# Quantised graph convolution block with normalised adjacency propagation and residual sums

A Trainium2 kernel in raw Bass, and a series of changes to it. Each change is traced through the code, then its result is given.

The kernel normalises and quantises 16 row tiles of x, multiplies them by a quantised weight, quantises the result again and aggregates it over the adjacency in three column chunks, adding x. A second normalisation feeds a product with the symmetrised, degree-scaled adjacency and a further adjacency product, each in two chunks, before the last residual sum. Sync streams adjacency tiles through four-slot rings, the scalar engine makes rounded high parts, the vector engine makes low residuals and does the clipping and rounding, gpsimd takes the powers, and the tensor engine accumulates into eight PSUM banks. Nothing is scheduled automatically: every cross-engine order, and most same-engine ones, is a semaphore count that the code raises and waits for.

## The inputs

The reference program's inputs, by name, type and shape:

~~~text
x: float32 [2048, 512]
adj: float32 [2048, 2048]
L0_gnn_adj_scaling_factor: float32 []
L0_gnn_weight: float32 [512, 512]
L0_gnn_wgt_alpha: float32 []
L0_gnn_act_alpha: float32 []
L0_gnn_act_alpha2: float32 []
~~~

## The kernel

This version passes the check below.

~~~python
from contextlib import ExitStack
import concourse.bass as bass
from concourse import mybir
F32 = mybir.dt.float32
F32R = mybir.dt.float32r
BF16 = mybir.dt.bfloat16
ALU = mybir.AluOpType
ACT = mybir.ActivationFunctionType
AX_X = mybir.AxisListType.X
P = 128
ACT_LEVELS = 15.0
WGT_LEVELS = 7.0
MAGIC = 1.5 * 2.0 ** 23
TINY = 2.0 ** -126
EPS = 1e-5
RING = 4
CHUNKS = [(0, 6), (6, 5), (11, 5), (0, 8), (8, 8), (0, 8), (8, 8)]
LAYER = [1, 1, 1, 2, 2, 3, 3]
BANKS = 8
def quantised_gnn_block(nc, x, adj, adj_t, weight, scalars, out):
    N, D = x.shape
    T = N // P
    KC = D // P
    QT = T // 4
    HALF = KC // 2
    WIDE = max(n for _, n in CHUNKS) * P
    tiles_before = [sum(n for _, n in CHUNKS[:c]) for c in range(len(CHUNKS))]
    x_rows = x.rearrange("(t p) d -> t p d", p=P)
    out_rows = out.rearrange("(t p) d -> t p d", p=P)
    adj_rows = adj.rearrange("(t p) i -> t p i", p=P)
    adj_t_rows = adj_t.rearrange("(t p) i -> t p i", p=P)
    with ExitStack() as ctx:
        def sb(name, shape, dt=F32):
            return ctx.enter_context(nc.sbuf_tensor(name, shape, dt))
        def sem(name):
            return ctx.enter_context(nc.semaphore(name))
        x_sb = sb("x_sb", [P, T, D])
        moving = sb("moving", [P, 3 * T // 2, 2, D], F32R)
        stage_t = sb("stage_t", [P, RING, WIDE])
        stage_a = sb("stage_a", [P, RING, WIDE])
        w_hi = sb("w_hi", [P, 2, WIDE], F32R)
        w_lo = sb("w_lo", [P, 2, WIDE], F32R)
        wgt = sb("wgt", [P, KC, D])
        wgt_q = sb("wgt_q", [P, KC, D], BF16)
        y0 = sb("y0", [P, 2, D])
        z_full = y0
        xq = sb("xq", [P, 2, D], BF16)
        xq_t = sb("xq_t", [P, 2, KC, P], BF16)
        sup = sb("sup", [P, 2, D])
        ident = sb("ident", [P, P], BF16)
        two_i = sb("two_i", [P, 3, P])
        mean_w = sb("mean_w", [P, P])
        par = sb("par", [P, 4])
        rec = sb("rec", [P, 4])
        cst = sb("cst", [P, 8])
        wst = sb("wst", [P, KC, 6])
        wmv = sb("wmv", [P, 8])
        bn0 = sb("bn0", [P, RING, 6])
        mv0 = sb("mv0", [P, RING, 2])
        rstd0 = sb("rstd0", [P, RING])
        bias0 = sb("bias0", [P, RING])
        eps_col = sb("eps_col", [P, 1])
        zero_col = sb("zero_col", [P, 1])
        mean_rstd0 = sb("mean_rstd0", [P, RING])
        eps0 = sb("eps0", [P, RING])
        eps1 = sb("eps1", [P, 2])
        minus_half = sb("minus_half", [P, T])
        bn1 = sb("bn1", [P, 2, 6])
        mv1 = sb("mv1", [P, 2, 2])
        mean1 = sb("mean1", [P, T])
        rstd1 = sb("rstd1", [P, T])
        parts = sb("parts", [P, 6, T])
        deg_sum = sb("deg_sum", [P, T])
        deg = sb("deg", [P, T])
        deg_safe = sb("deg_safe", [P, T])
        root = sb("root", [P, T])
        mask = sb("mask", [P, T])
        dinv = sb("dinv", [P, T])
        half_dinv = sb("half_dinv", [P, T])
        z_scale = sb("z_scale", [P, T])
        z_bias = sb("z_bias", [P, T])
        bank = ctx.enter_context(nc.psum_tensor("bank", [P, BANKS, D], F32))
        turned = bank[:, 6, :].bitcast(BF16)
        support = bank[:, 7, :]
        filler = two_i[:].rearrange("p b c -> p (b c)").bitcast(BF16)[:, 0:D]
        x_loaded = [sem(f"x_loaded{i}") for i in range(RING)]
        t_loaded = [sem(f"t_loaded{i}") for i in range(RING)]
        a_loaded = [sem(f"a_loaded{i}") for i in range(RING)]
        wgt_loaded = [sem(f"wgt_loaded{i}") for i in range(KC)]
        par_loaded, stored, stored_odd = sem("par_loaded"), sem("stored"), sem("stored_odd")
        ident_zero, ident_ready, ones_ready, columns_ready, cst_done = (
            sem(s) for s in ("ident_zero", "ident_ready", "ones_ready", "columns_ready", "cst_done"))
        wgt_stat, wgt_avg, wgt_rstd = sem("wgt_stat"), sem("wgt_avg"), sem("wgt_rstd")
        wgt_centred, wgt_centred_act, wgt_scaled, wgt_clipped, wgt_done, wgt_done_act = (
            sem(s) for s in ("wgt_centred", "wgt_centred_act", "wgt_scaled", "wgt_clipped", "wgt_done",
                             "wgt_done_act"))
        aggregates = sem("aggregates")
        bn0_done, mv0_done, eps0_done, rstd0_done, prod0_done, norm0_ready = (
            sem(s) for s in ("bn0_done", "mv0_done", "eps0_done", "rstd0_done", "prod0_done", "norm0_ready"))
        y_ready, y_clipped, xq_ready = sem("y_ready"), sem("y_clipped"), sem("xq_ready")
        turned_ready, xq_t_ready, support_done, sup_ready, sup_clipped, q_ready = (
            sem(s) for s in ("turned_ready", "xq_t_ready", "support_done", "sup_ready", "sup_clipped", "q_ready"))
        hi_ready, lo_ready, weights_used = sem("hi_ready"), sem("lo_ready"), sem("weights_used")
        rows_summed = sem("rows_summed")
        sym_added, sym_ready = sem("sym_added"), sem("sym_ready")
        tile_done, tile_read = sem("tile_done"), sem("tile_read")
        bn1_done, mv1_done, eps1_done, norm1_done = (sem(s) for s in ("bn1_done", "mv1_done", "eps1_done", "norm1_done"))
        deg_summed, deg_ready, deg_root, deg_done, halved = (
            sem(s) for s in ("deg_summed", "deg_ready", "deg_root", "deg_done", "halved"))
        z_scaled, scale_done = sem("z_scaled"), sem("scale_done")
        z_full_ready, z_hi_ready, z_ready, u_hi_ready = (
            sem(s) for s in ("z_full_ready", "z_hi_ready", "z_ready", "u_hi_ready"))
        block = ctx.enter_context(nc.Block())
        def ahead(n, j, by):
            return n + (j + by) // 4, (j + by) % 4
        def u_pair(k):
            return k
        def z_pair(k):
            return T // 2 + k
        q_all = moving[:, T:T + T // 2, :, :].rearrange("p a h d -> p (a h) d")
        def store(eng, t, signal):
            eng.wait_ge(tile_read, 2 * T + t + 1)
            eng.dma_start(out_rows[t], x_sb[:, t, :]).then_inc(signal, 16)
        @block.sync
        def _(sp):
            def load_x(n, j):
                if not isinstance(n, int) or n > 0:
                    sp.wait_ge(x_loaded[j], 16 * n)
                sp.dma_start(x_sb[:, 4 * n + j, :], x_rows[4 * n + j]).then_inc(x_loaded[j], 16)
            def load_step(c, n, j):
                first, tiles = CHUNKS[c]
                cols = slice(first * P, (first + tiles) * P)
                g = T * c + 4 * n + j
                if c > 0 or not isinstance(n, int) or n > 0:
                    sp.wait_ge(lo_ready, g - RING + 1)
                    if LAYER[c] == 1 or (c == 3 and isinstance(n, int)):
                        sp.wait_ge(rows_summed, g - RING + 1)
                sp.dma_start(stage_t[:, j, :tiles * P], adj_t_rows[4 * n + j][:, cols]).then_inc(t_loaded[j], 16)
                if LAYER[c] < 3:
                    sp.dma_start(stage_a[:, j, :tiles * P], adj_rows[4 * n + j][:, cols]).then_inc(a_loaded[j], 16)
            sp.dma_start(par[:], scalars).then_inc(par_loaded, 16)
            for i in range(KC):
                sp.dma_start(wgt[:, i, :], weight[i * P:(i + 1) * P, :]).then_inc(wgt_loaded[i], 16)
            for j in range(4):
                load_x(0, j)
            for j in range(4):
                load_step(0, 0, j)
                load_x(1, j)
            for j in range(4):
                load_x(2, j)
            load_x(3, 0)
            load_x(3, 1)
            load_step(0, 1, 0)
            load_x(3, 2)
            load_step(0, 1, 1)
            load_x(3, 3)
            load_step(0, 1, 2)
            load_step(0, 1, 3)
            with sp.Fori(2, QT) as n:
                for j in range(4):
                    load_step(0, n, j)
            for c in range(1, len(CHUNKS)):
                for j in range(4 if c == 3 else 0):
                    load_step(c, 0, j)
                with sp.Fori(1 if c == 3 else 0, QT) as n:
                    for j in range(4):
                        load_step(c, n, j)
            with sp.Fori(0, T // 2) as t:
                store(sp, t, stored)
            for t in range(T // 2, T, 2):
                store(sp, t, stored)
            sp.wait_ge(stored, 16 * (T // 2 + T // 4))
        @block.gpsimd
        def _(pool):
            nc.gpsimd.memset(mean_w[:], 1.0 / P).then_inc(ones_ready, 1)
            nc.gpsimd.memset(minus_half[:], -0.5).then_inc(columns_ready, 1)
            nc.gpsimd.memset(eps_col[:], EPS).then_inc(columns_ready, 1)
            nc.gpsimd.memset(zero_col[:], 0.0).then_inc(columns_ready, 1)
            nc.gpsimd.memset(ident[:], 0.0).then_inc(ident_zero, 1)
            nc.gpsimd.memset(two_i[:], 0.0).then_inc(ident_zero, 1)
            pool.wait_ge(ident_zero, 2)
            for diagonal, value in ((ident[:], 1.0), (two_i[:, 0, :], 2.0)):
                nc.gpsimd.affine_select(out=diagonal, in_=diagonal, compare_op=ALU.not_equal, fill=value, base=0,
                                        pattern=[[-1, P]], channel_multiplier=1).then_inc(ident_ready, 1)
            def norm_x(n, j):
                t = 4 * n + j
                pool.wait_ge(mv0_done, t + 1)
                if not isinstance(n, int) or n > 0:
                    pool.wait_ge(y_ready, t - RING + 1)
                nc.gpsimd.tensor_tensor(eps0[:, j:j + 1], mv0[:, j, 1:2], eps_col[:], ALU.add).then_inc(eps0_done, 1)
                pool.wait_ge(eps0_done, t + 1)
                nc.gpsimd.tensor_tensor(rstd0[:, j:j + 1], eps0[:, j:j + 1], minus_half[:, 0:1],
                                        ALU.pow).then_inc(rstd0_done, 1)
                pool.wait_ge(rstd0_done, t + 1)
                nc.gpsimd.tensor_tensor(mean_rstd0[:, j:j + 1], mv0[:, j, 0:1], rstd0[:, j:j + 1],
                                        ALU.mult).then_inc(prod0_done, 1)
                pool.wait_ge(prod0_done, t + 1)
                nc.gpsimd.tensor_tensor(bias0[:, j:j + 1], zero_col[:], mean_rstd0[:, j:j + 1],
                                        ALU.subtract).then_inc(norm0_ready, 1)
            def norm_x1(t, b):
                pool.wait_ge(mv1_done, t + 1)
                nc.gpsimd.tensor_copy(mean1[:, t:t + 1], mv1[:, b, 0:1]).then_inc(eps1_done, 1)
                nc.gpsimd.tensor_tensor(eps1[:, b:b + 1], mv1[:, b, 1:2], eps_col[:], ALU.add).then_inc(eps1_done, 1)
                pool.wait_ge(eps1_done, 2 * t + 2)
                nc.gpsimd.tensor_tensor(rstd1[:, t:t + 1], eps1[:, b:b + 1], minus_half[:, 0:1],
                                        ALU.pow).then_inc(norm1_done, 1)
            pool.wait_ge(columns_ready, 3)
            norm_x(0, 0)
            pool.wait_ge(wgt_stat, KC + 5)
            nc.gpsimd.tensor_tensor(wmv[:, 6:7], wmv[:, 5:6], minus_half[:, 0:1], ALU.pow).then_inc(wgt_rstd, 1)
            for j in range(1, 4):
                norm_x(0, j)
            with pool.Fori(1, QT) as n:
                for j in range(4):
                    norm_x(n, j)
            def root_degrees(b):
                pool.wait_ge(deg_ready, 2 * b + 2)
                nc.gpsimd.tensor_tensor(root[:, 4 * b:4 * b + 4], deg_safe[:, 4 * b:4 * b + 4], minus_half[:, 0:4],
                                        ALU.pow).then_inc(deg_root, 1)
            for t in range(8):
                norm_x1(t, t % 2)
            root_degrees(0)
            for t in range(8, 11):
                norm_x1(t, t % 2)
            for b in range(1, 4):
                root_degrees(b)
            for t in range(11, T):
                norm_x1(t, t % 2)
        @block.scalar
        def _(act):
            def normalise_x(n, j):
                t = 4 * n + j
                act.wait_ge(norm0_ready, t + 1)
                if not isinstance(n, int) or t >= 2:
                    act.wait_ge(xq_ready, t - 1)
                nc.scalar.activation(y0[:, j % 2, :], x_sb[:, t, :], ACT.Relu, scale=rstd0[:, j:j + 1],
                                     bias=bias0[:, j:j + 1]).then_inc(y_ready, 1)
            def copy_turned(n, j):
                t = 4 * n + j
                act.wait_ge(turned_ready, t + 1)
                if not isinstance(n, int) or t >= 2:
                    act.wait_ge(support_done, t - 1)
                nc.scalar.activation(xq_t[:, j % 2, :, :].rearrange("p c r -> p (c r)"), turned[:, 0:D],
                                     ACT.Copy).then_inc(xq_t_ready, 1)
            def relu_support(n, j):
                t = 4 * n + j
                act.wait_ge(support_done, t + 1)
                if not isinstance(n, int) or t >= 2:
                    act.wait_ge(q_ready, t - 1)
                nc.scalar.activation(sup[:, j % 2, :], support, ACT.Relu, scale=cst[:, 1:2]).then_inc(sup_ready, 1)
            def split_hi(c, n, j):
                tiles = CHUNKS[c][1]
                g = T * c + 4 * n + j
                if LAYER[c] == 2:
                    act.wait_ge(sym_ready, g - 3 * T + 1)
                else:
                    act.wait_ge(t_loaded[j], 16 * (QT * c + n + 1))
                if not isinstance(n, int) or n > 0 or j >= 2:
                    act.wait_ge(weights_used, (T - 1) * c + 4 * n + j - 1)
                elif c > 0 and j == 0:
                    act.wait_ge(weights_used, (T - 1) * c)
                elif c > 0:
                    act.wait_ge(tile_done, tiles_before[c])
                sums = {"accum_out": parts[:, c, bass.ds(4 * n + j, 1)]} if LAYER[c] == 1 else {}
                nc.scalar.activation(w_hi[:, j % 2, :tiles * P], stage_t[:, j, :tiles * P], ACT.Copy,
                                     **sums).then_inc(hi_ready, 1)
            def sum_rows(c, n, j):
                tiles = CHUNKS[c][1]
                act.wait_ge(a_loaded[j], 16 * (QT * c + n + 1))
                nc.scalar.activation(stage_a[:, j, :tiles * P], stage_a[:, j, :tiles * P], ACT.Copy,
                                     accum_out=parts[:, 3 + c, bass.ds(4 * n + j, 1)]).then_inc(rows_summed, 1)
            def full_z(n, j):
                t = 4 * n + j
                if not isinstance(n, int) or t >= 2:
                    act.wait_ge(z_ready, t - 1)
                nc.scalar.activation(z_full[:, j % 2, :], x_sb[:, t, :], ACT.Relu, scale=z_scale[:, bass.ds(t, 1)],
                                     bias=z_bias[:, bass.ds(t, 1)]).then_inc(z_full_ready, 1)
                act.wait_ge(z_full_ready, t + 1)
                nc.scalar.activation(moving[:, z_pair(t), 0, :], z_full[:, j % 2, :], ACT.Copy).then_inc(z_hi_ready, 1)
            def hi_u(t):
                act.wait_ge(tile_done, T + t + 1)
                nc.scalar.activation(moving[:, u_pair(t), 0, :], bank[:, t % BANKS, :], ACT.Copy,
                                     scale=half_dinv[:, t:t + 1]).then_inc(u_hi_ready, 1)
            def slot0(n, j):
                static = isinstance(n, int)
                s = 4 * n + j if static else None
                split_hi_here = not static or s + 1 < T
                if split_hi_here:
                    split_hi(0, *ahead(n, j, 1))
                    relu_support(*ahead(n, j, 1))
                if not static or s + 5 < T:
                    normalise_x(*ahead(n, j, 5))
                if split_hi_here:
                    sum_rows(0, *ahead(n, j, 1))
            act.wait_ge(wgt_stat, KC + 2)
            nc.scalar.activation(wgt[:, :HALF, :], wgt[:, :HALF, :], ACT.Identity,
                                 bias=wmv[:, 2:3]).then_inc(wgt_centred_act, 1)
            normalise_x(0, 0)
            normalise_x(0, 1)
            copy_turned(0, 0)
            act.wait_ge(wgt_clipped, 1)
            nc.scalar.activation(wgt_q[:, :HALF, :], wgt[:, :HALF, :], ACT.Copy, bias=-MAGIC).then_inc(wgt_done_act, 1)
            split_hi(0, 0, 0)
            split_hi(0, 0, 1)
            act.wait_ge(cst_done, 5)
            relu_support(0, 0)
            copy_turned(0, 1)
            normalise_x(0, 2)
            relu_support(0, 1)
            copy_turned(0, 2)
            normalise_x(0, 3)
            sum_rows(0, 0, 0)
            normalise_x(1, 0)
            sum_rows(0, 0, 1)
            normalise_x(1, 1)
            with act.Fori(0, 2) as n:
                for j in range(4):
                    slot0(*ahead(n, j, 1))
            for s in range(9, T):
                slot0(s // 4, s % 4)
            split_hi(1, 0, 0)
            split_hi(1, 0, 1)
            sum_rows(1, 0, 0)
            sum_rows(1, 0, 1)
            for j in range(2, 4):
                split_hi(1, 0, j)
                sum_rows(1, 0, j)
            with act.Fori(1, QT) as n:
                for j in range(4):
                    split_hi(1, n, j)
                    sum_rows(1, n, j)
            split_hi(2, 0, 0)
            split_hi(2, 0, 1)
            sum_rows(2, 0, 0)
            sum_rows(2, 0, 1)
            for j in range(2, 4):
                split_hi(2, 0, j)
                sum_rows(2, 0, j)
            with act.Fori(1, 2) as n:
                for j in range(4):
                    split_hi(2, n, j)
                    sum_rows(2, n, j)
            for k in range(8, T):
                split_hi(2, k // 4, k % 4)
                sum_rows(2, k // 4, k % 4)
                if k == 8:
                    act.wait_ge(z_scaled, 1)
                if k % 2 == 0:
                    full_z(0, k // 2 - 4)
            for k in range(T):
                split_hi(3, k // 4, k % 4)
                if k in (0, 4, 7):
                    act.wait_ge(z_scaled, {0: 2, 4: 3, 7: 4}[k])
                if k + 4 < T:
                    full_z(*ahead(0, k, 4))
            for c in range(4, 7):
                for j in range(4):
                    split_hi(c, 0, j)
                    if c < 6 and j == 0:
                        for t in range(8 * (c - 4), 8 * (c - 3)):
                            hi_u(t)
                with act.Fori(1, QT) as n:
                    for j in range(4):
                        split_hi(c, n, j)
            for t in range(T // 2 + 1, T, 2):
                store(act, t, stored_odd)
            act.wait_ge(stored_odd, 16 * T // 4)
        @block.vector
        def _(dve):
            def moments_x(n, j):
                dve.wait_ge(x_loaded[j], 16 * (n + 1))
                nc.vector.bn_stats(bn0[:, j, :], x_sb[:, 4 * n + j, :]).then_inc(bn0_done, 1)
            def aggregate_x(n, j):
                t = 4 * n + j
                if not isinstance(n, int) or n > 0:
                    dve.wait_ge(norm0_ready, t - RING + 1)
                dve.wait_ge(bn0_done, t + 1)
                dve.sem_inc(aggregates, 1)
                nc.vector.bn_aggr(mv0[:, j, :], bn0[:, j, :]).then_inc(mv0_done, 1)
            def stats_x(n, j):
                moments_x(n, j)
                aggregate_x(n, j)
            def clip_x(n, j):
                t = 4 * n + j
                dve.wait_ge(y_ready, t + 1)
                nc.vector.tensor_scalar(y0[:, j % 2, :], y0[:, j % 2, :], cst[:, 0:1], ACT_LEVELS, ALU.mult,
                                        ALU.min).then_inc(y_clipped, 1)
            def round_x(n, j):
                t = 4 * n + j
                if not isinstance(n, int) or t >= 2:
                    dve.wait_ge(turned_ready, t - 1)
                dve.wait_ge(y_clipped, t + 1)
                nc.vector.tensor_scalar(xq[:, j % 2, :], y0[:, j % 2, :], MAGIC, MAGIC, ALU.add,
                                        ALU.subtract).then_inc(xq_ready, 1)
            def clip_support(n, j):
                dve.wait_ge(sup_ready, 4 * n + j + 1)
                nc.vector.tensor_scalar(sup[:, j % 2, :], sup[:, j % 2, :], cst[:, 2:3], ACT_LEVELS, ALU.mult,
                                        ALU.min).then_inc(sup_clipped, 1)
            def round_support(n, j):
                t = 4 * n + j
                dve.wait_ge(sup_clipped, t + 1)
                nc.vector.tensor_scalar(q_all[:, t, :], sup[:, j % 2, :], MAGIC, MAGIC, ALU.add,
                                        ALU.subtract).then_inc(q_ready, 1)
            def quantise_x(n, j):
                clip_x(n, j)
                round_x(n, j)
            def quantise_support(n, j):
                clip_support(n, j)
                round_support(n, j)
            def copy_turned(n, j):
                t = 4 * n + j
                dve.wait_ge(turned_ready, t + 1)
                dve.wait_ge(support_done, t - 1)
                nc.vector.tensor_copy(xq_t[:, j % 2, :, :].rearrange("p c r -> p (c r)"),
                                      turned[:, 0:D]).then_inc(xq_t_ready, 1)
            def split_lo(c, n, j):
                cols = CHUNKS[c][1] * P
                dve.wait_ge(hi_ready, T * c + 4 * n + j + 1)
                nc.vector.tensor_tensor(w_lo[:, j % 2, :cols], stage_t[:, j, :cols], w_hi[:, j % 2, :cols].bitcast(F32),
                                        ALU.subtract).then_inc(lo_ready, 1)
            def symmetrise(c, n, j):
                k = 4 * n + j
                done = T * (c - 3) + k + 1
                dve.wait_ge(t_loaded[j], 16 * (QT * c + n + 1))
                dve.wait_ge(a_loaded[j], 16 * (QT * c + n + 1))
                nc.vector.tensor_tensor(stage_t[:, j, :], stage_t[:, j, :], stage_a[:, j, :],
                                        ALU.add).then_inc(sym_added, 1)
                dve.wait_ge(sym_added, done)
                block_at = bass.ds((4 * (n % 2) + j) * P, P)
                which = n // 2 if c == 3 else 1 - n // 2
                nc.vector.tensor_tensor(stage_t[:, j, block_at], stage_t[:, j, block_at], two_i[:, which, :],
                                        ALU.add).then_inc(sym_ready, 1)
            def add_x(t):
                dve.wait_ge(tile_done, t + 1)
                nc.vector.scalar_tensor_tensor(out=x_sb[:, t, :], in0=bank[:, t % BANKS, :], scalar=cst[:, 3:4],
                                               in1=x_sb[:, t, :], op0=ALU.mult, op1=ALU.add).then_inc(tile_read, 1)
            def stats_x1(t, b):
                dve.wait_ge(tile_read, t + 1)
                nc.vector.bn_stats(bn1[:, b, :], x_sb[:, t, :]).then_inc(bn1_done, 1)
                if not isinstance(t, int) or t >= 2:
                    dve.wait_ge(norm1_done, t - 1)
                dve.wait_ge(bn1_done, t + 1)
                dve.sem_inc(aggregates, 1)
                nc.vector.bn_aggr(mv1[:, b, :], bn1[:, b, :]).then_inc(mv1_done, 1)
            def scale_z(first, end, batch):
                dve.wait_ge(norm1_done, end)
                nc.vector.tensor_tensor(z_scale[:, first:end], rstd1[:, first:end], dinv[:, first:end],
                                        ALU.mult).then_inc(scale_done, 1)
                dve.wait_ge(scale_done, batch)
                nc.vector.scalar_tensor_tensor(out=z_bias[:, first:end], in0=mean1[:, first:end], scalar=-1.0,
                                               in1=z_scale[:, first:end], op0=ALU.mult,
                                               op1=ALU.mult).then_inc(z_scaled, 1)
            def split_z(n, j):
                t = 4 * n + j
                dve.wait_ge(z_hi_ready, t + 1)
                nc.vector.tensor_tensor(moving[:, z_pair(t), 1, :], z_full[:, j % 2, :],
                                        moving[:, z_pair(t), 0, :].bitcast(F32), ALU.subtract).then_inc(z_ready, 1)
            def lo_u(t):
                dve.wait_ge(u_hi_ready, t + 1)
                nc.vector.scalar_tensor_tensor(out=moving[:, u_pair(t), 1, :], in0=bank[:, t % BANKS, :],
                                               scalar=half_dinv[:, t:t + 1],
                                               in1=moving[:, u_pair(t), 0, :].bitcast(F32), op0=ALU.mult,
                                               op1=ALU.subtract).then_inc(tile_read, 1)
            def add_x1(t):
                dve.wait_ge(tile_done, 2 * T + t + 1)
                nc.vector.tensor_tensor(x_sb[:, t, :], bank[:, t % BANKS, :], x_sb[:, t, :],
                                        ALU.add).then_inc(tile_read, 1)
            dve.wait_ge(par_loaded, 16)
            nc.vector.reciprocal(rec[:], par[:]).then_inc(cst_done, 1)
            dve.wait_ge(cst_done, 1)
            nc.vector.tensor_scalar(cst[:, 0:1], rec[:, 2:3], ACT_LEVELS, None, ALU.mult).then_inc(cst_done, 1)
            nc.vector.tensor_scalar(cst[:, 1:2], par[:, 2:3], par[:, 1:2], 1.0 / (ACT_LEVELS * WGT_LEVELS), ALU.mult,
                                    ALU.mult).then_inc(cst_done, 1)
            nc.vector.tensor_scalar(cst[:, 2:3], rec[:, 3:4], ACT_LEVELS, None, ALU.mult).then_inc(cst_done, 1)
            nc.vector.tensor_scalar(cst[:, 4:5], rec[:, 1:2], WGT_LEVELS, None, ALU.mult).then_inc(cst_done, 1)
            nc.vector.tensor_scalar(cst[:, 5:6], rec[:, 0:1], par[:, 0:1], par[:, 3:4], ALU.mult,
                                    ALU.mult).then_inc(cst_done, 1)
            dve.wait_ge(cst_done, 6)
            nc.vector.tensor_scalar(cst[:, 3:4], cst[:, 5:6], 1.0 / ACT_LEVELS, None, ALU.mult).then_inc(cst_done, 1)
            for i in range(KC):
                dve.wait_ge(wgt_loaded[i], 16)
                nc.vector.bn_stats(wst[:, i, :], wgt[:, i, :]).then_inc(wgt_stat, 1)
            dve.wait_ge(wgt_stat, KC)
            nc.vector.bn_aggr(wmv[:, 0:2], wst[:]).then_inc(wgt_stat, 1)
            stats_x(0, 0)
            dve.wait_ge(wgt_avg, 1)
            nc.vector.tensor_scalar(wmv[:, 2:3], bank[:, 0, 0:1], -1.0, None, ALU.mult).then_inc(wgt_stat, 1)
            dve.wait_ge(wgt_stat, KC + 2)
            nc.vector.tensor_tensor(wmv[:, 3:4], wmv[:, 0:1], wmv[:, 2:3], ALU.add).then_inc(wgt_stat, 1)
            dve.wait_ge(wgt_stat, KC + 3)
            nc.vector.scalar_tensor_tensor(out=wmv[:, 4:5], in0=wmv[:, 3:4], scalar=wmv[:, 3:4], in1=wmv[:, 1:2],
                                           op0=ALU.mult, op1=ALU.add).then_inc(wgt_stat, 1)
            stats_x(0, 1)
            dve.wait_ge(wgt_avg, 2)
            nc.vector.tensor_scalar(wmv[:, 5:6], bank[:, 1, 0:1], D * D / (D * D - 1.0), None,
                                    ALU.mult).then_inc(wgt_stat, 1)
            nc.vector.tensor_scalar(wgt[:, HALF:, :], wgt[:, HALF:, :], wmv[:, 2:3], None,
                                    ALU.add).then_inc(wgt_centred, 1)
            dve.wait_ge(wgt_rstd, 1)
            nc.vector.tensor_tensor(wmv[:, 7:8], wmv[:, 6:7], cst[:, 4:5], ALU.mult).then_inc(wgt_stat, 1)
            clip_x(0, 0)
            dve.wait_ge(wgt_stat, KC + 6)
            dve.wait_ge(wgt_centred_act, 1)
            nc.vector.tensor_scalar(wgt[:, :HALF, :], wgt[:, :HALF, :], wmv[:, 7:8], MAGIC, ALU.mult,
                                    ALU.add).then_inc(wgt_scaled, 1)
            round_x(0, 0)
            dve.wait_ge(wgt_centred, 1)
            nc.vector.tensor_scalar(wgt[:, HALF:, :], wgt[:, HALF:, :], wmv[:, 7:8], MAGIC, ALU.mult,
                                    ALU.add).then_inc(wgt_scaled, 1)
            for i, part in enumerate((slice(0, HALF), slice(HALF, KC))):
                dve.wait_ge(wgt_scaled, i + 1)
                nc.vector.tensor_scalar(wgt[:, part, :], wgt[:, part, :], MAGIC + WGT_LEVELS, MAGIC - WGT_LEVELS,
                                        ALU.min, ALU.max).then_inc(wgt_clipped, 1)
            dve.wait_ge(wgt_clipped, 2)
            nc.vector.tensor_scalar(wgt_q[:, HALF:, :], wgt[:, HALF:, :], MAGIC, None,
                                    ALU.subtract).then_inc(wgt_done, 1)
            def slot0(n, j):
                static = isinstance(n, int)
                s = 4 * n + j if static else None
                if not static or s + 1 < T:
                    split_lo(0, *ahead(n, j, 1))
                if not static or s + 2 < T:
                    copy_turned(*ahead(n, j, 2))
                if not static or s + 1 < T:
                    clip_support(*ahead(n, j, 1))
                if not static or s + 6 < T:
                    moments_x(*ahead(n, j, 6))
                if not static or s + 1 < T:
                    round_support(*ahead(n, j, 1))
                if not static or s + 4 < T:
                    clip_x(*ahead(n, j, 4))
                if not static or s + 6 < T:
                    aggregate_x(*ahead(n, j, 6))
                if not static or s + 4 < T:
                    round_x(*ahead(n, j, 4))
            quantise_x(0, 1)
            stats_x(0, 2)
            split_lo(0, 0, 0)
            quantise_support(0, 0)
            stats_x(0, 3)
            quantise_x(0, 2)
            stats_x(1, 0)
            quantise_support(0, 1)
            split_lo(0, 0, 1)
            quantise_x(0, 3)
            stats_x(1, 1)
            stats_x(1, 2)
            quantise_x(1, 0)
            with dve.Fori(0, 2) as n:
                for j in range(4):
                    slot0(*ahead(n, j, 1))
            for s in range(9, T):
                slot0(s // 4, s % 4)
            split_lo(1, 0, 0)
            for t in range(0, 3):
                add_x(t)
            split_lo(1, 0, 1)
            for t in range(3, 5):
                add_x(t)
            split_lo(1, 0, 2)
            add_x(5)
            split_lo(1, 0, 3)
            for j in range(4):
                split_lo(1, 1, j)
                if j % 2:
                    stats_x1(j // 2, j // 2)
            with dve.Fori(2, QT) as n:
                for j in range(4):
                    split_lo(1, n, j)
                    if j % 2:
                        stats_x1(2 * n - 2 + j // 2, j // 2)
            def degrees(b):
                at = slice(4 * b, 4 * b + 4)
                dve.wait_ge(hi_ready, 2 * T + 4 * b + 4)
                dve.wait_ge(rows_summed, 2 * T + 4 * b + 4)
                nc.vector.tensor_reduce(deg_sum[:, at], parts[:, :, at].rearrange("p s t -> p t s"), AX_X,
                                        ALU.add).then_inc(deg_summed, 1)
                dve.wait_ge(deg_summed, 2 * b + 1)
                nc.vector.tensor_scalar(deg[:, at], deg_sum[:, at], 0.5, 1.0, ALU.mult, ALU.add).then_inc(deg_summed, 1)
                dve.wait_ge(deg_summed, 2 * b + 2)
                nc.vector.tensor_scalar(mask[:, at], deg[:, at], 0.0, None, ALU.is_gt).then_inc(deg_ready, 1)
                nc.vector.tensor_scalar(deg_safe[:, at], deg[:, at], TINY, None, ALU.max).then_inc(deg_ready, 1)
            def inverse_roots(b):
                at = slice(4 * b, 4 * b + 4)
                dve.wait_ge(deg_root, b + 1)
                nc.vector.tensor_tensor(dinv[:, at], root[:, at], mask[:, at], ALU.mult).then_inc(deg_done, 1)
                dve.wait_ge(deg_done, b + 1)
                nc.vector.tensor_scalar(half_dinv[:, at], dinv[:, at], 0.5, None, ALU.mult).then_inc(halved, 1)
            split_lo(2, 0, 0)
            for t in range(6, 8):
                add_x(t)
            split_lo(2, 0, 1)
            for t in range(8, 11):
                add_x(t)
            beside = {2: [(stats_x1, 6, 0)], 3: [(stats_x1, 7, 1)],
                      4: [(degrees, 0), (stats_x1, 8, 0)],
                      5: [(inverse_roots, 0), (scale_z, 0, 4, 1)],
                      6: [(stats_x1, 9, 1)], 7: [(stats_x1, 10, 0)],
                      8: [(degrees, 1)],
                      9: [(inverse_roots, 1), (scale_z, 4, 8, 2), (split_z, 0, 0)],
                      10: [], 11: [(split_z, 0, 1)],
                      12: [(degrees, 2)],
                      13: [(inverse_roots, 2), (scale_z, 8, 11, 3), (split_z, 0, 2)],
                      14: [(symmetrise, 3, 0, 0)],
                      15: [(split_z, 0, 3)]}
            for k in range(2, T):
                split_lo(2, k // 4, k % 4)
                for work, *args in beside[k]:
                    work(*args)
            beside = {0: [(symmetrise, 3, 0, 1)] + [(add_x, t) for t in range(11, T)],
                      1: [(split_z, 1, 0), (symmetrise, 3, 0, 2), (stats_x1, 11, 1)],
                      2: [(split_z, 1, 1), (symmetrise, 3, 0, 3), (stats_x1, 12, 0), (degrees, 3)],
                      3: [(split_z, 1, 2), (symmetrise, 3, 1, 0), (stats_x1, 13, 1), (inverse_roots, 3)],
                      4: [(split_z, 1, 3), (symmetrise, 3, 1, 1), (stats_x1, 14, 0)],
                      5: [(split_z, 2, 0), (symmetrise, 3, 1, 2), (stats_x1, 15, 1)],
                      6: [(split_z, 2, 1), (symmetrise, 3, 1, 3), (scale_z, 11, T, 4)]}
            for k in range(T):
                split_lo(3, k // 4, k % 4)
                if k in beside:
                    for work, *args in beside[k]:
                        work(*args)
                else:
                    if k < T - 1:
                        symmetrise(3, *ahead(0, k, 1))
                    if k + 3 < T:
                        split_z(*ahead(0, k, 3))
                    if k >= T - 2:
                        symmetrise(4, 0, k - T + 2)
            for j in range(4):
                split_lo(4, 0, j)
                if j == 0:
                    for t in range(0, 8):
                        lo_u(t)
                symmetrise(4, *ahead(0, j, 2))
            with dve.Fori(1, QT - 1) as n:
                for j in range(4):
                    split_lo(4, n, j)
                    symmetrise(4, *ahead(n, j, 2))
            for j in range(4):
                split_lo(4, QT - 1, j)
                if j < 2:
                    symmetrise(4, QT - 1, j + 2)
            for c, finish in ((5, lo_u), (6, add_x1)):
                for j in range(4):
                    split_lo(c, 0, j)
                    if j == 0:
                        for t in range(8, T) if c == 5 else range(0, 8):
                            finish(t)
                with dve.Fori(1, QT) as n:
                    for j in range(4):
                        split_lo(c, n, j)
            for t in range(8, T):
                add_x1(t)
        @block.tensor
        def _(pe):
            def transpose_x(n, j):
                t = 4 * n + j
                pe.wait_ge(xq_ready, t + 1)
                if not isinstance(n, int) or t >= 1:
                    pe.wait_ge(xq_t_ready, t)
                for i in range(KC):
                    last = nc.tensor.transpose(turned[:, i * P:(i + 1) * P], xq[:, j % 2, i * P:(i + 1) * P], ident[:])
                last.then_inc(turned_ready, 1)
            def support_product(n, j, second_half=False):
                t = 4 * n + j
                pe.wait_ge(xq_t_ready, t + 1)
                if not isinstance(n, int) or t >= 1:
                    pe.wait_ge(sup_ready, t)
                for i in range(KC):
                    if second_half and i == HALF:
                        pe.wait_ge(wgt_done, 1)
                    last = nc.tensor.matmul(support, xq_t[:, j % 2, i, :], wgt_q[:, i, :], start=(i == 0),
                                            stop=(i == KC - 1))
                last.then_inc(support_done, 1)
            def step(c, k, parity, first=False, last=False):
                start_tile, tiles = CHUNKS[c]
                layer = LAYER[c]
                pe.wait_ge(lo_ready, T * c + k + 1)
                if c == 0:
                    pe.wait_ge(q_ready, k + 1)
                if c == 3:
                    pe.wait_ge(z_ready, k + 1)
                if c == 5:
                    pe.wait_ge(tile_read, T + k + 1)
                hi, lo = w_hi[:, parity], w_lo[:, parity]
                if layer == 1:
                    passes = [(hi, q_all[:, k, :]), (lo, q_all[:, k, :])]
                else:
                    pair = z_pair(k) if layer == 2 else u_pair(k)
                    passes = [(hi, moving[:, pair, 0, :]), (hi, moving[:, pair, 1, :]), (lo, moving[:, pair, 0, :])]
                for i in range(tiles):
                    t = start_tile + i
                    order = T * (layer - 1) + t
                    if first and order >= BANKS:
                        pe.wait_ge(tile_read, order - BANKS + 1)
                    for m, (w, mov) in enumerate(passes):
                        mm = nc.tensor.matmul(bank[:, t % BANKS, :], w[:, i * P:(i + 1) * P], mov,
                                              start=(first and m == 0), stop=(last and m == len(passes) - 1))
                    if last:
                        mm.then_inc(tile_done, 1)
                if not last:
                    mm.then_inc(weights_used, 1)
            def keep_busy(products):
                for _ in range(products):
                    nc.tensor.matmul(bank[:, 5, :], ident[:], filler, start=True, stop=True)
            pe.wait_ge(ident_ready, 2)
            keep_busy(10)
            pe.wait_ge(ones_ready, 1)
            for i, column in ((0, 0), (1, 4)):
                pe.wait_ge(wgt_stat, (KC + 1, KC + 4)[i])
                nc.tensor.matmul(bank[:, i, 0:1], mean_w[:], wmv[:, column:column + 1], start=True,
                                 stop=True).then_inc(wgt_avg, 1)
            keep_busy(13)
            transpose_x(0, 0)
            keep_busy(9)
            pe.wait_ge(wgt_done_act, 1)
            support_product(0, 0, second_half=True)
            transpose_x(0, 1)
            keep_busy(4)
            def slot0(n, j, last=False):
                static = isinstance(n, int)
                s = 4 * n + j if static else None
                step(0, 4 * n + j, j % 2, last=last)
                if not static or s + 2 < T:
                    support_product(*ahead(n, j, 2))
                if not static or s + 3 < T:
                    transpose_x(*ahead(n, j, 3))
            support_product(0, 1)
            transpose_x(0, 2)
            step(0, 0, 0, first=True)
            support_product(0, 2)
            transpose_x(0, 3)
            with pe.Fori(0, 3) as n:
                for j in range(4):
                    slot0(*ahead(n, j, 1))
            for s in range(13, T):
                slot0(s // 4, s % 4, last=(s == T - 1))
            for c in range(1, len(CHUNKS)):
                step(c, 0, 0, first=True)
                step(c, 1, 1)
                with pe.Fori(1, T // 2 - 1) as m:
                    for j in range(2):
                        step(c, 2 * m + j, j)
                step(c, T - 2, 0)
                step(c, T - 1, 1, last=True)
def kernel(x, adj, L0_gnn_adj_scaling_factor, L0_gnn_weight, L0_gnn_wgt_alpha, L0_gnn_act_alpha, L0_gnn_act_alpha2):
    import numpy as np
    import concourse.bacc as bacc
    from concourse.bass_utils import run_bass_kernel_spmd
    adj = np.asarray(adj)
    scalars = [np.asarray(s).reshape(1) for s in (L0_gnn_adj_scaling_factor, L0_gnn_wgt_alpha, L0_gnn_act_alpha,
                                                  L0_gnn_act_alpha2)]
    arrays = {
        "x": np.ascontiguousarray(x),
        "adj": np.ascontiguousarray(adj),
        "adj_t": np.ascontiguousarray(adj.T),
        "weight": np.ascontiguousarray(L0_gnn_weight),
        "scalars": np.ascontiguousarray(np.broadcast_to(np.concatenate(scalars)[None, :], (P, len(scalars)))),
    }
    nc = bacc.Bacc("TRN2", target_bir_lowering=False, num_devices=1)
    args = [nc.dram_tensor(f"in_{name}", a.shape, F32, kind="ExternalInput").ap() for name, a in arrays.items()]
    out = nc.dram_tensor("out", arrays["x"].shape, F32, kind="ExternalOutput").ap()
    quantised_gnn_block(nc, *args, out)
    result = run_bass_kernel_spmd(nc, [{f"in_{name}": a for name, a in arrays.items()}], core_ids=[0])
    return result.results[0]["out"]
~~~

## The check

Each version is built for the chip and then run in the instruction-level simulator with its race detector on. The run must end, and the outputs must be finite and agree with the reference within bounds. A version can fail by a data race (a PSUM bank conflict among them), a semaphore race, a deadlock, NaN or inf, wrong values, a read of memory that it has not written, or a refusal by the build. The simulator fills memory that was never written with NaN and refuses most reads of bytes that still belong to an earlier tile.

## Change 1, to the kernel above

~~~diff
--- before.py
+++ after.py
@@ -17,6 +17,7 @@
 CHUNKS = [(0, 6), (6, 5), (11, 5), (0, 8), (8, 8), (0, 8), (8, 8)]
 LAYER = [1, 1, 1, 2, 2, 3, 3]
 BANKS = 8
+WARM_UP = 2
 def quantised_gnn_block(nc, x, adj, adj_t, weight, scalars, out):
     N, D = x.shape
     T = N // P
@@ -82,7 +83,6 @@
         bank = ctx.enter_context(nc.psum_tensor("bank", [P, BANKS, D], F32))
         turned = bank[:, 6, :].bitcast(BF16)
         support = bank[:, 7, :]
-        filler = two_i[:].rearrange("p b c -> p (b c)").bitcast(BF16)[:, 0:D]
         x_loaded = [sem(f"x_loaded{i}") for i in range(RING)]
         t_loaded = [sem(f"t_loaded{i}") for i in range(RING)]
         a_loaded = [sem(f"a_loaded{i}") for i in range(RING)]
@@ -297,9 +297,9 @@
                                  bias=wmv[:, 2:3]).then_inc(wgt_centred_act, 1)
             normalise_x(0, 0)
             normalise_x(0, 1)
-            copy_turned(0, 0)
             act.wait_ge(wgt_clipped, 1)
             nc.scalar.activation(wgt_q[:, :HALF, :], wgt[:, :HALF, :], ACT.Copy, bias=-MAGIC).then_inc(wgt_done_act, 1)
+            copy_turned(0, 0)
             split_hi(0, 0, 0)
             split_hi(0, 0, 1)
             act.wait_ge(cst_done, 5)
@@ -498,12 +498,10 @@
                                     ALU.add).then_inc(wgt_centred, 1)
             dve.wait_ge(wgt_rstd, 1)
             nc.vector.tensor_tensor(wmv[:, 7:8], wmv[:, 6:7], cst[:, 4:5], ALU.mult).then_inc(wgt_stat, 1)
-            clip_x(0, 0)
             dve.wait_ge(wgt_stat, KC + 6)
             dve.wait_ge(wgt_centred_act, 1)
             nc.vector.tensor_scalar(wgt[:, :HALF, :], wgt[:, :HALF, :], wmv[:, 7:8], MAGIC, ALU.mult,
                                     ALU.add).then_inc(wgt_scaled, 1)
-            round_x(0, 0)
             dve.wait_ge(wgt_centred, 1)
             nc.vector.tensor_scalar(wgt[:, HALF:, :], wgt[:, HALF:, :], wmv[:, 7:8], MAGIC, ALU.mult,
                                     ALU.add).then_inc(wgt_scaled, 1)
@@ -511,6 +509,7 @@
                 dve.wait_ge(wgt_scaled, i + 1)
                 nc.vector.tensor_scalar(wgt[:, part, :], wgt[:, part, :], MAGIC + WGT_LEVELS, MAGIC - WGT_LEVELS,
                                         ALU.min, ALU.max).then_inc(wgt_clipped, 1)
+            quantise_x(0, 0)
             dve.wait_ge(wgt_clipped, 2)
             nc.vector.tensor_scalar(wgt_q[:, HALF:, :], wgt[:, HALF:, :], MAGIC, None,
                                     ALU.subtract).then_inc(wgt_done, 1)
@@ -661,14 +660,12 @@
                 for i in range(KC):
                     last = nc.tensor.transpose(turned[:, i * P:(i + 1) * P], xq[:, j % 2, i * P:(i + 1) * P], ident[:])
                 last.then_inc(turned_ready, 1)
-            def support_product(n, j, second_half=False):
+            def support_product(n, j):
                 t = 4 * n + j
                 pe.wait_ge(xq_t_ready, t + 1)
                 if not isinstance(n, int) or t >= 1:
                     pe.wait_ge(sup_ready, t)
                 for i in range(KC):
-                    if second_half and i == HALF:
-                        pe.wait_ge(wgt_done, 1)
                     last = nc.tensor.matmul(support, xq_t[:, j % 2, i, :], wgt_q[:, i, :], start=(i == 0),
                                             stop=(i == KC - 1))
                 last.then_inc(support_done, 1)
@@ -700,23 +697,20 @@
                         mm.then_inc(tile_done, 1)
                 if not last:
                     mm.then_inc(weights_used, 1)
-            def keep_busy(products):
-                for _ in range(products):
-                    nc.tensor.matmul(bank[:, 5, :], ident[:], filler, start=True, stop=True)
-            pe.wait_ge(ident_ready, 2)
-            keep_busy(10)
             pe.wait_ge(ones_ready, 1)
             for i, column in ((0, 0), (1, 4)):
                 pe.wait_ge(wgt_stat, (KC + 1, KC + 4)[i])
                 nc.tensor.matmul(bank[:, i, 0:1], mean_w[:], wmv[:, column:column + 1], start=True,
                                  stop=True).then_inc(wgt_avg, 1)
-            keep_busy(13)
+            pe.wait_ge(x_loaded[0], 16)
+            for i in range(WARM_UP):
+                nc.tensor.matmul(bank[:, i + 2, :], mean_w[:], x_sb[:, 0, :], start=True, stop=True)
+            pe.wait_ge(ident_ready, 1)
             transpose_x(0, 0)
-            keep_busy(9)
+            pe.wait_ge(wgt_done, 1)
             pe.wait_ge(wgt_done_act, 1)
-            support_product(0, 0, second_half=True)
+            support_product(0, 0)
             transpose_x(0, 1)
-            keep_busy(4)
             def slot0(n, j, last=False):
                 static = isinstance(n, int)
                 s = 4 * n + j if static else None
~~~

The change replaces the filler products with two warm-up products on x_sb, lowers the ident_ready wait to 1, moves copy_turned(0, 0) and quantise_x(0, 0) later, and waits for wgt_done before support_product. Two things are to be checked: whether two_i's diagonal write is ordered before symmetrise reads it, and whether the moved calls leave no cycle among the engines' waits.

On the gpsimd queue the two `affine_select` calls write `ident`, then `two_i[:, 0, :]`; further down, the `ALU.pow` into `wmv[:, 6:7]` raises `wgt_rstd`. The Trainium skill's page "GPSIMD Engine Reference" has each core finish its share of an instruction before starting the next, and an instruction complete once all eight cores are done. So `wgt_rstd` at 1 means `two_i` is written, and the vector engine passes `dve.wait_ge(wgt_rstd, 1)` well before its first `symmetrise`. Likewise `ident_ready` at 1 covers `ident`, the one of the two that the transposes read.

`quantise_x(0, 0)` needs `y_ready` 1 from `normalise_x(0, 0)`, which stands ahead of the scalar engine's `wgt_clipped` wait and needs `norm0_ready` 1 and, before it, `wgt_stat` KC + 2. `wgt_clipped` reaches 2 ahead of `quantise_x(0, 0)`. Its `xq_ready` 1 frees `transpose_x(0, 0)`, whose `turned_ready` 1 frees `copy_turned(0, 0)`; `wgt_done` follows on the vector queue. No wait depends on itself.

The warm-up products wait for `x_loaded[0]`, and `step(0, 0, 0, first=True)` restarts banks 2 and 3 before anything reads them.

Verdict: it passes the check.

Result: the version passed the check.

## Change 2, to the kernel above

~~~diff
--- before.py
+++ after.py
@@ -484,9 +484,9 @@
             nc.vector.bn_aggr(wmv[:, 0:2], wst[:]).then_inc(wgt_stat, 1)
             stats_x(0, 0)
             dve.wait_ge(wgt_avg, 1)
-            nc.vector.tensor_scalar(wmv[:, 2:3], bank[:, 0, 0:1], -1.0, None, ALU.mult).then_inc(wgt_stat, 1)
+            nc.vector.tensor_copy(wmv[:, 2:3], bank[:, 0, 0:1]).then_inc(wgt_stat, 1)
             dve.wait_ge(wgt_stat, KC + 2)
-            nc.vector.tensor_tensor(wmv[:, 3:4], wmv[:, 0:1], wmv[:, 2:3], ALU.add).then_inc(wgt_stat, 1)
+            nc.vector.tensor_tensor(wmv[:, 3:4], wmv[:, 0:1], wmv[:, 2:3], ALU.subtract).then_inc(wgt_stat, 1)
             dve.wait_ge(wgt_stat, KC + 3)
             nc.vector.scalar_tensor_tensor(out=wmv[:, 4:5], in0=wmv[:, 3:4], scalar=wmv[:, 3:4], in1=wmv[:, 1:2],
                                            op0=ALU.mult, op1=ALU.add).then_inc(wgt_stat, 1)
@@ -537,10 +537,12 @@
             stats_x(0, 2)
             split_lo(0, 0, 0)
             quantise_support(0, 0)
-            stats_x(0, 3)
-            quantise_x(0, 2)
+            moments_x(0, 3)
+            clip_x(0, 2)
+            aggregate_x(0, 3)
+            round_x(0, 2)
+            quantise_support(0, 1)
             stats_x(1, 0)
-            quantise_support(0, 1)
             split_lo(0, 0, 1)
             quantise_x(0, 3)
             stats_x(1, 1)
@@ -672,8 +674,9 @@
                     last = nc.tensor.matmul(support, xq_t[:, j % 2, i, :], wgt_q[:, i, :], start=(i == 0),
                                             stop=(i == KC - 1))
                 last.then_inc(support_done, 1)
-            def step(c, k, parity, first=False, last=False):
+            def step(c, k, parity, first=False, last=False, part=None):
                 start_tile, tiles = CHUNKS[c]
+                part = part or (0, tiles)
                 layer = LAYER[c]
                 pe.wait_ge(lo_ready, T * c + k + 1)
                 if c == 0:
@@ -688,7 +691,7 @@
                 else:
                     pair = z_pair(k) if layer == 2 else u_pair(k)
                     passes = [(hi, moving[:, pair, 0, :]), (hi, moving[:, pair, 1, :]), (lo, moving[:, pair, 0, :])]
-                for i in range(tiles):
+                for i in range(*part):
                     t = start_tile + i
                     order = T * (layer - 1) + t
                     if first and order >= BANKS:
@@ -698,7 +701,7 @@
                                               start=(first and m == 0), stop=(last and m == len(passes) - 1))
                     if last:
                         mm.then_inc(tile_done, 1)
-                if not last:
+                if not last and part[1] == tiles:
                     mm.then_inc(weights_used, 1)
             def keep_busy(products):
                 for _ in range(products):
@@ -716,7 +719,7 @@
             pe.wait_ge(wgt_done_act, 1)
             support_product(0, 0, second_half=True)
             transpose_x(0, 1)
-            keep_busy(4)
+            keep_busy(3)
             def slot0(n, j, last=False):
                 static = isinstance(n, int)
                 s = 4 * n + j if static else None
@@ -726,14 +729,17 @@
                 if not static or s + 3 < T:
                     transpose_x(*ahead(n, j, 3))
             support_product(0, 1)
-            transpose_x(0, 2)
-            step(0, 0, 0, first=True)
-            support_product(0, 2)
-            transpose_x(0, 3)
-            with pe.Fori(0, 3) as n:
-                for j in range(4):
-                    slot0(*ahead(n, j, 1))
-            for s in range(13, T):
+            half = CHUNKS[0][1] // 2
+            for k in range(2):
+                step(0, k, k, first=(k == 0), part=(0, half))
+                transpose_x(0, k + 2)
+                step(0, k, k, first=(k == 0), part=(half, 2 * half))
+                support_product(0, k + 2)
+            transpose_x(1, 0)
+            with pe.Fori(0, 2) as n:
+                for j in range(4):
+                    slot0(*ahead(n, j, 2))
+            for s in range(10, T):
                 slot0(s // 4, s % 4, last=(s == T - 1))
             for c in range(1, len(CHUNKS)):
                 step(c, 0, 0, first=True)
~~~

The change stores the weight mean in wmv[:, 2:3] without negation, subtracts it for wmv[:, 3:4], reorders early vector work, and splits the first two calls of step into halves between transposes. Two things are to be checked: whether every reader of wmv[:, 2:3] applies the sign now stored, and whether the split steps keep the order that lo_ready, q_ready and weights_used require.

`wmv[:, 2:3]` now holds plus the mean, and it has three readers. `wmv[:, 3:4]` becomes `wmv[:, 0:1]` minus it, the same difference that feeds the variance. The scalar engine's Identity activation still takes it as `bias=wmv[:, 2:3]`, and an activation adds its bias. The vector engine's instruction on `wgt[:, HALF:, :]` still uses `ALU.add`. Both halves therefore become weight plus mean, off by twice the mean, and `wmv[:, 7:8]` scales that error into the quantised levels.

The first two steps run as column tiles 0 to 2 and 3 to 5 of six. Each part waits for `lo_ready` k + 1 and `q_ready` k + 1, each bank gets `start` once, and only the part with `part[1] == tiles` raises `weights_used`, so the count is still one per step. `transpose_x(0, 2)` between the parts needs `xq_ready` 3, which `round_x(0, 2)` raises without needing `weights_used`.

The order holds, but the weights do not. `xq` has one sign after Relu and a common scale, so the common offset adds up over the whole contraction in `support` and reaches the output.

Verdict: it gives wrong values.

Result: the version gave wrong values.

~~~text
output 0 (2048, 512): relative error 7.754e-02 (under 2e-2 is asked for); farthest at (1828, 409): 17.092357635498047 for 22.991989135742188
~~~

## Change 3, on top of change 1

~~~diff
--- before.py
+++ after.py
@@ -499,19 +499,12 @@
             dve.wait_ge(wgt_rstd, 1)
             nc.vector.tensor_tensor(wmv[:, 7:8], wmv[:, 6:7], cst[:, 4:5], ALU.mult).then_inc(wgt_stat, 1)
             dve.wait_ge(wgt_stat, KC + 6)
-            dve.wait_ge(wgt_centred_act, 1)
-            nc.vector.tensor_scalar(wgt[:, :HALF, :], wgt[:, :HALF, :], wmv[:, 7:8], MAGIC, ALU.mult,
-                                    ALU.add).then_inc(wgt_scaled, 1)
-            dve.wait_ge(wgt_centred, 1)
-            nc.vector.tensor_scalar(wgt[:, HALF:, :], wgt[:, HALF:, :], wmv[:, 7:8], MAGIC, ALU.mult,
-                                    ALU.add).then_inc(wgt_scaled, 1)
-            for i, part in enumerate((slice(0, HALF), slice(HALF, KC))):
-                dve.wait_ge(wgt_scaled, i + 1)
-                nc.vector.tensor_scalar(wgt[:, part, :], wgt[:, part, :], MAGIC + WGT_LEVELS, MAGIC - WGT_LEVELS,
-                                        ALU.min, ALU.max).then_inc(wgt_clipped, 1)
-            quantise_x(0, 0)
-            dve.wait_ge(wgt_clipped, 2)
-            nc.vector.tensor_scalar(wgt_q[:, HALF:, :], wgt[:, HALF:, :], MAGIC, None,
+            nc.vector.tensor_scalar(wgt[:], wgt[:], wmv[:, 2:3], wmv[:, 7:8], ALU.subtract,
+                                    ALU.mult).then_inc(wgt_done, 1)
+            dve.wait_ge(wgt_done, 1)
+            nc.vector.tensor_scalar(wgt[:], wgt[:], MAGIC, MAGIC + WGT_LEVELS, ALU.add, ALU.min).then_inc(wgt_done, 1)
+            dve.wait_ge(wgt_done, 2)
+            nc.vector.tensor_scalar(wgt_q[:], wgt[:], MAGIC - WGT_LEVELS, MAGIC, ALU.max,
                                     ALU.subtract).then_inc(wgt_done, 1)
             def slot0(n, j):
                 static = isinstance(n, int)
~~~

The change replaces the vector engine's scaling, clipping and rounding of wgt, with the quantise_x(0, 0) among them, by three whole-tensor instructions that signal wgt_done. Two things are to be checked: whether every remaining wait on wgt_clipped, wgt_done_act and xq_ready has an instruction that raises its count, and whether both halves of wgt are centred exactly once given the sign in wmv[:, 2:3].

The scalar engine still runs `act.wait_ge(wgt_clipped, 1)` ahead of the activation that raises `wgt_done_act`, and no line raises `wgt_clipped` any more. Without `quantise_x(0, 0)`, `clip_x(0, 1)` brings `y_clipped` to 1 where `round_x(0, 1)` asks for 2, so `xq_ready` stays at 0. These waits make a deadlock, but that shows only when no engine can proceed.

`wmv[:, 2:3]` holds minus the mean. The Identity activation adds it to `wgt[:, :HALF, :]` and the vector engine's `ALU.add` to `wgt[:, HALF:, :]`; the new `ALU.subtract` takes it off again, leaving neither half centred.

The instruction with that `ALU.subtract` issues before any standstill. It reads all of `wgt[:]`, including the half that the Identity activation writes, and its gate is `dve.wait_ge(wgt_stat, KC + 6)`, raised by the vector engine itself. Its earlier waits rest on DMA, vector, tensor and gpsimd counts, none of which follows that activation. `wgt_centred_act` is still raised, but nobody waits for it. The read of `wgt` races with the scalar engine's write.

Verdict: it fails with a data race.

Result: the version failed with a data race.

~~~text
RaceCondition: Single-core race (core 0)
READ(wgt) without proper synchronization with prior op WRITE(wgt) which is Activation instruction #1, but this READ is only synchronized with Activation instructions through #0.
Prior Instruction I-746 : ACT Activation wait:S[wgt_stat]>=6 out=[dt.float32@wgt_set:[[2048, 128], [1, 1024]]] in=[dt.float32@wgt_set:[[2048, 128], [1, 1024]], dt.float32@wmv_set+2:[[8, 128], [1, 1]], 1, 0] func=ActivationFunctionType.Identity  update:S[wgt_centred_act]++1
[cut]
~~~

## Change 4, to the kernel above

~~~diff
--- before.py
+++ after.py
@@ -667,8 +667,6 @@
                 if not isinstance(n, int) or t >= 1:
                     pe.wait_ge(sup_ready, t)
                 for i in range(KC):
-                    if second_half and i == HALF:
-                        pe.wait_ge(wgt_done, 1)
                     last = nc.tensor.matmul(support, xq_t[:, j % 2, i, :], wgt_q[:, i, :], start=(i == 0),
                                             stop=(i == KC - 1))
                 last.then_inc(support_done, 1)
~~~

The change removes the wait on wgt_done that support_product makes before its second half when second_half is set. Two things are to be checked: whether the first support_product's reads of wgt_q[:, HALF:, :] are ordered after the vector engine's write by the waits that remain, and whether later products are ordered after that write through xq_ready, turned_ready and xq_t_ready.

The vector engine issues, in this order, `round_x(0, 0)`, the scaling of the second half, the clip of the first half (`wgt_clipped` 1), the clip of the second half (`wgt_clipped` 2) and the write of `wgt_q[:, HALF:, :]` with `wgt_done`. Ahead of the first `support_product` the tensor engine waits for `xq_ready` 1, `wgt_done_act` 1 and `xq_t_ready` 1; with t = 0 it skips `sup_ready`. `xq_ready` 1 comes from `round_x(0, 0)`. `wgt_done_act` comes from the scalar engine after `act.wait_ge(wgt_clipped, 1)`, and covers only `wgt_q[:, :HALF, :]`. `xq_t_ready` 1 follows `turned_ready` 1, and so `xq_ready` 1. The latest vector instruction these reach is the clip of the first half, two before the write. At i = HALF the matmul reads `wgt_q[:, i, :]` with nothing ordering it after that write.

For the later products, `support_product(0, 1)` needs `xq_t_ready` 2, hence `turned_ready` 2 and `xq_ready` 2 from `round_x(0, 1)`, which the vector queue holds behind the write. Those are covered; the second half of the first product is a data race on `wgt_q`.

Verdict: it fails with a data race.

Result: the version failed with a data race.

~~~text
RaceCondition: Single-core race (core 0)
READ(wgt_q) without proper synchronization with prior op WRITE(wgt_q) which is DVE instruction #29, but this READ is only synchronized with DVE instructions through #27.
Prior Instruction I-1535 : DVE TensorScalarPtr wait:S[wgt_clipped]>=2 out=[dt.bfloat16@wgt_q_set+1024:[[2048, 128], [1, 1024]]] in=[dt.float32@wgt_set+1024:[[2048, 128], [1, 1024]], 12582912] op0=AluOpType.subtract reverse0=False op1=AluOpType.bypass reverse1=False apply_transpose=False is_tensor_scalar_addr=False is_scalar_tensor_tensor=False is_tensor_tensor_scan=False negate_second_output=False  update:S[wgt_done]++1
[cut]
~~~
